# A change to a kernel

A Trainium2 kernel in raw Bass. Each change is traced through the code before it is run; then its result is given, and at the end why.

## The inputs

The reference program's inputs, by name, type and shape:

~~~text
L0_attn_x: float32 [16, 256, 128]
L0_attn_gamma: float32 [1, 1, 128]
L0_attn_beta: float32 [1, 1, 128]
L0_attn_w_qkv: float32 [128, 384]
L0_attn_w_out: float32 [128, 128]
L0_attn_b_out: float32 [128]
L0_ffn_gate_w: float32 [8, 128]
L0_ffn_w1: float32 [8, 128, 128]
L0_ffn_w2: float32 [8, 128, 128]
L0_ffn_w3: float32 [8, 128, 128]
L0_ffn_sw1: float32 [128, 128]
L0_ffn_sw2: float32 [128, 128]
L0_ffn_sw3: float32 [128, 128]
L0_ffn_expert_bias: float32 [8]
L1_attn_Wq: float32 [128, 1024]
L1_attn_Wk: float32 [128, 1024]
L1_attn_Wv: float32 [128, 1024]
L1_attn_Wo: float32 [1024, 128]
L1_attn_Kq: float32 [16, 64, 64]
L1_attn_Kk: float32 [16, 64, 64]
L1_ffn_Wqkv: float32 [6, 128, 3072]
L1_ffn_q_scale: float32 [6, 64]
L1_ffn_k_scale: float32 [6, 64]
L1_ffn_Wo: float32 [6, 1024, 128]
L1_ffn_ln_g: float32 [6, 128]
L1_ffn_ln_b: float32 [6, 128]
L1_ffn_W1: float32 [6, 128, 682]
L1_ffn_b1: float32 [6, 682]
L1_ffn_W2: float32 [6, 341, 128]
L1_ffn_b2: float32 [6, 128]
~~~

## The kernel

This version passes the check below. Parts that the changes do not touch are left out, as marked.

~~~python
from contextlib import ExitStack
import numpy as np
import concourse.bass as bass
from concourse import mybir
F32 = mybir.dt.float32
F32R = mybir.dt.float32r
BF16 = mybir.dt.bfloat16
I32 = mybir.dt.int32
ACT = mybir.ActivationFunctionType
ALU = mybir.AluOpType
AX = mybir.AxisListType
P = 128
D = 128
NBLK = 32
NSEQ = 16
SEQ = 256
H = 16
HD = 64
INNER = H * HD
PAIRS = H // 2
DEPTH = 6
WIN = 32
FH = 341
FT = [(0, 128), (128, 128), (256, 85)]
# ... lines 25 to 31 stand in the diff
def norm_stats(nc, ctx, X, tag, residual=None):
    def sb(name, shape):
        return ctx.enter_context(nc.sbuf_tensor(name + tag, shape, F32))
    mean = sb("mean", [P, NBLK])
    rstd = sb("rstd", [P, NBLK])
    with ExitStack() as inner:
        def sem(name):
            return inner.enter_context(nc.semaphore(name + tag))
        st = inner.enter_context(nc.sbuf_tensor("lst" + tag, [P, NBLK, 6], F32))
        mv = inner.enter_context(nc.sbuf_tensor("lmv" + tag, [P, NBLK, 2], F32))
# ... lines 42 to 48 stand in the diff
        powered = sem("powered")
        block = inner.enter_context(nc.Block())
        parts = [slice(0, NBLK // 2), slice(NBLK // 2, NBLK)]
        @block.vector
        def _(dve):
            dve.memset(half[:], -0.5).then_inc(half_set, 1)
            if residual is not None:
                for part in parts:
                    dve.tensor_tensor(X[:, part], X[:, part], residual[:, part], ALU.add).then_inc(with_residual, 1)
            for a, part in enumerate(parts):
                if residual is not None:
                    dve.wait_ge(with_residual, a + 1)
# ... lines 61 to 68 left out
                dve.tensor_scalar(ve[:, part], mv[:, part, 1], EPS_LN, None, ALU.add).then_inc(kept, 1)
                dve.tensor_copy(mean[:, part], mv[:, part, 0])
        @block.gpsimd
        def _(pool):
            pool.wait_ge(half_set, 1)
            for a, part in enumerate(parts):
                pool.wait_ge(kept, a + 1)
# ... lines 76 to 78 left out
def norm_stage(nc, X, tag, residual=None):
    with ExitStack() as ctx:
        mean, rstd = norm_stats(nc, ctx, X, tag, residual)
        applied = ctx.enter_context(nc.semaphore("applied" + tag))
        block = ctx.enter_context(nc.Block())
        @block.vector
        def _(dve):
            for b in range(NBLK):
                dve.tensor_scalar(X[:, b], X[:, b], mean[:, b:b + 1], rstd[:, b:b + 1],
                                  ALU.subtract, ALU.mult).then_inc(applied, 1)
def linear_stage(nc, X, c, w):
    with ExitStack() as ctx:
        def sb(name, shape, dt=F32):
            return ctx.enter_context(nc.sbuf_tensor(name, shape, dt))
        counters = []
        def sem(name):
            counters.append(ctx.enter_context(nc.semaphore(name)))
            return counters[-1]
        def psum(name):
            return ctx.enter_context(nc.psum_tensor(name, [P, 512], F32))
# ... lines 99 to 117 left out
        oT = sb("a_oT", [P, GS, SEQ])
# ... lines 119 to 122 left out
        loaded = ctx.enter_context(nc.semaphore("a_loaded"))
        normed = sem("a_normed")
# ... lines 125 to 143 left out
        def _(sp):
# ... lines 145 to 150 left out
            sp.dma_start(bout[:], w["b_out"].rearrange("(o d) -> o d", o=1).to_broadcast([P, D])).then_inc(loaded, 16)
# ... lines 152 to 271 left out
def expert_stage(nc, X, c, w):
    NE = 8
    with ExitStack() as ctx:
        def sb(name, shape, dt=F32):
            return ctx.enter_context(nc.sbuf_tensor(name, shape, dt))
        counters = []
        def sem(name):
            counters.append(ctx.enter_context(nc.semaphore(name)))
            return counters[-1]
        def psum(name):
            return ctx.enter_context(nc.psum_tensor(name, [P, 512], F32))
# ... lines 283 to 294 left out
        first = sb("e_first", [P, NBLK])
# ... lines 296 to 323 left out
        mixed = sem("e_mixed")
# ... lines 325 to 490 left out
def feature_stage(nc, X, c, w):
    with ExitStack() as ctx:
        def sb(name, shape, dt=F32):
            return ctx.enter_context(nc.sbuf_tensor(name, shape, dt))
        counters = []
        def sem(name):
            counters.append(ctx.enter_context(nc.semaphore(name)))
            return counters[-1]
        def psum(name, n=512):
            return ctx.enter_context(nc.psum_tensor(name, [P, n], F32))
# ... lines 501 to 507 left out
        raw = sb("g_raw", [P, 2, 2, INNER])
# ... lines 509 to 513 left out
        V = sb("g_V", [P, 2, 2, H, HD + 1])
        qT = sb("g_qT", [P, 2, H, SEQ])
        kT = sb("g_kT", [P, 2, H, SEQ])
        at = sb("g_at", [P, 2, 3 * P])
# ... lines 518 to 520 left out
        oT = sb("g_oT", [P, PAIRS, SEQ])
        sco = [psum("g_sco0"), psum("g_sco1")]
        tur = psum("g_tur")
        wop = tur
        acc = [psum("g_acc0"), psum("g_acc1")]
        gen = psum("g_gen")
        trn = [psum("g_trn0"), psum("g_trn1")]
# ... lines 528 to 533 left out
        proj_drained = sem("g_proj_drained")
        turn_full = sem("g_turn_full")
        turn_kept = sem("g_turn_kept")
# ... lines 537 to 545 left out
        mixed = sem("g_mixed")
        z_kept = sem("g_z_kept")
        z_recip = sem("g_z_recip")
        head_out = sem("g_head_out")
# ... lines 550 to 567 left out
        def _(pe):
# ... lines 569 to 591 left out
            def scores(n, par, h, first):
                N = n * H + h
                if h == 0:
                    pe.wait_ge(turn_kept, count(n * F_TURN + F_TURN))
                    pe.wait_ge(proj_drained, count(n * F_PROJ + F_PROJ))
                if not (first and h < 2):
                    pe.wait_ge(masked, count(N - 1))
                s = sco[h % 2]
                pe.matmul(s[:, 0:SEQ], kT[:, par, h, 0:P], qT[:, par, h], start=True, stop=True)
                pe.matmul(s[:, SEQ:SEQ + P], kT[:, par, h, P:SEQ], qT[:, par, h, P:SEQ],
                          start=True, stop=True).then_inc(scored, 1)
            def mix(n, par, h, first=False):
                N = n * H + h
                pe.wait_ge(masked, count(N + 1))
                if h % 2 == 0 and not (first and h < 4):
                    pe.wait_ge(head_out, count(n * PAIRS + h // 2 - 1))
                a, o = at[:, h % 2], (h % 2) * 130
                bank = acc[h // 2 % 2]
                pe.matmul(bank[:, o:o + 65], a[:, 0:P], V[:, par, 0, h], start=True, stop=True)
                pe.matmul(bank[:, o + 65:o + 130], a[:, P:SEQ], V[:, par, 0, h], start=True, stop=False)
                pe.matmul(bank[:, o + 65:o + 130], a[:, SEQ:SEQ + P], V[:, par, 1, h],
                          start=False, stop=True).then_inc(mixed, 1)
# ... lines 614 to 714 left out
            def heads(n, par, first=False, ahead=2):
                for h in range(H):
                    if ahead >= 1:
                        project(n + 1, 1 - par, h)
                    if ahead >= 2:
                        project(n + 2, par, h - H)
                    if ahead >= 1:
                        exponentials(n + 1, h)
                    if ahead >= 2:
                        exponentials(n + 2, h - H)
                    if h in F_OUT_TURN_STEPS:
                        drain_out(n, F_OUT_TURN_STEPS.index(h))
                    if h + H in F_OUT_TURN_STEPS and not first:
                        drain_out(n - 1, F_OUT_TURN_STEPS.index(h + H))
# ... lines 729 to 746 left out
        def _(dve):
# ... lines 748 to 786 left out
            def mask(n, h, first):
                N = n * H + h
# ... lines 789 to 791 left out
                dve.tensor_tensor(at[:, h % 2], sco[h % 2][:, 0:3 * P], tri[:], ALU.mult).then_inc(masked, 1)
            def drain_pair(n, r, first=False):
                Q = n * PAIRS + r
                dve.wait_ge(mixed, count(n * H + 2 * r + 2))
# ... lines 796 to 804 left out
                dve.tensor_tensor(on[:, :, 2 * r:2 * r + 2].rearrange("p k h d -> p h k d"), a[:, :, :, 0:HD],
                                  zi.rearrange("p (h k) -> p h k", h=2)[:, :, :, None].to_broadcast([P, 2, 2, HD]),
                                  ALU.mult).then_inc(head_out, 1)
# ... lines 808 to 811 left out
            def heads(n, par, first=False, ahead=2):
                for h in range(H):
                    if (h - F_DRAIN_LAG) % 2 == 0:
                        if h >= F_DRAIN_LAG:
                            drain_pair(n, (h - F_DRAIN_LAG) // 2, first)
                        elif not first:
                            drain_pair(n - 1, PAIRS + (h - F_DRAIN_LAG) // 2)
# ... lines 819 to 829 left out
            dve.memset(V[:].rearrange("p a k h d -> p (a k h) d")[:, :, HD:HD + 1], 1.0).then_inc(ones_set, 1)
            dve.wait_ge(loaded, LOADED)
            for j in range(4):
# ... lines 833 to 835 left out
                dve.tensor_copy(to[:, :, a], sco[a][:].rearrange("p (r f) -> p r f", f=HD)).then_inc(fold_kept, 1)
# ... lines 837 to 895 left out
PROJ = 13
TURN = 8
NEWTON = 11
PROJ_ORDER = [(k, part, a) for k in range(2) for part in range(2) for a in range(2)] \
# ... lines 900 to 906 stand in the diff
LAST_STEP = 29
# ... lines 908 to 914 left out
SCORE_STEPS = (0, 8)
HIGHEST_STEPS = (4, 12)
# ... lines 917 to 923 stand in the diff
SPLIT_STEPS = (6, 8, 10)
ROWS = 16
def slot_index(n, slot, head=False, tail=False):
    if slot < 9:
        return n * PROJ + (slot if head else slot - 4 if slot < 5 else slot - 2)
    return (n + 1) * PROJ - 4 + (slot - 9 if tail else (5, 6, 11, 12)[slot - 9])
def slot_place(slot, head=False, tail=False):
    if slot < 9:
        return slot if head or slot < 5 else slot + 2
    return slot - 9 if tail else (5, 6, 11, 12)[slot - 9]
def slot_qkv(k, part):
    return 1 + PROJ_ORDER.index((k, part, 1))
# ... lines 936 to 942 stand in the diff
        counters = []
        def sem(name):
            counters.append(ctx.enter_context(nc.semaphore(name)))
            return counters[-1]
        wqkv_hi = sb("wqkv_hi", [P, 3 * INNER], F32R)
        wqkv_lo = sb("wqkv_lo", [P, 3 * INNER], F32R)
# ... lines 949 to 956 left out
        b2 = sb("b2", [P, D])
# ... lines 958 to 960 left out
        mask = sb("mask", [P, 512], BF16)
        identb = sb("identb", [P, P], BF16)
# ... lines 963 to 969 stand in the diff
        wqkv = spare[:, 0:3 * INNER]
# ... lines 971 to 973 left out
        rs = sb("rs", [P, 4 * H])
# ... lines 975 to 989 stand in the diff
            return ap if len(shape) == 1 else ap.rearrange("p (a n) -> p a n", a=shape[0])
        mask32 = within(0, 512)
        xs4 = within(0, 4, D)
        xn = within(512, 4, D)
# ... lines 994 to 1005 left out
        def psum(name, banks=1):
            shape = [P, 512] if banks == 1 else [P, banks, 512]
            return ctx.enter_context(nc.psum_tensor(name, shape, F32))
        sco = psum("sco", 2)
        acc = [psum("acc0"), psum("acc1")]
        wop = psum("wop")
        gen0 = psum("gen0")
        trn = psum("trn")
        aux = psum("aux")
        gate_ps, up_ps, out_ps = [sco[:, 0], sco[:, 1]], [acc[0][:], acc[1][:]], aux
# ... lines 1016 to 1018 left out
        const_in = ctx.enter_context(nc.semaphore("const_in"))
        wqkv_in = ctx.enter_context(nc.semaphore("wqkv_in"))
        attn_w_in = ctx.enter_context(nc.semaphore("attn_w_in"))
# ... lines 1022 to 1027 stand in the diff
        w1_high = sem("w1_high")
        w1_low = sem("w1_low")
# ... lines 1030 to 1034 left out
        proj_drained = sem("proj_drained")
        turn_full = sem("turn_full")
        turn_kept = sem("turn_kept")
# ... lines 1038 to 1046 left out
        lowered = sem("lowered")
        exped = sem("exped")
# ... lines 1049 to 1055 stand in the diff
        attn_added = sem("attn_added")
        f_staged = sem("f_staged")
# ... lines 1058 to 1077 left out
        def _(sp):
# ... lines 1079 to 1081 left out
            sp.dma_start(mask32, c["mask"]).then_inc(const_in, 16)
            def load_attn(l):
                sp.wait_ge(rotated, count(l * NSEQ * 4))
                sp.wait_ge(const_in, 32)
                sp.dma_start(wqkv, w["Wqkv"][bass.ds(l, 1)].rearrange("o d n -> (o d) n")).then_inc(wqkv_in, 16)
                sp.wait_ge(tables, count(l))
                sp.wait_ge(const_in, 32)
                sp.dma_start(qks[:, 0], w["q_scale"][bass.ds(l, 1)].to_broadcast([P, HD])).then_inc(attn_w_in, 16)
                sp.dma_start(qks[:, 1], w["k_scale"][bass.ds(l, 1)].to_broadcast([P, HD])).then_inc(attn_w_in, 16)
                sp.wait_ge(projected, count(l * NSEQ))
                sp.wait_ge(const_in, 32)
                sp.dma_start(wo[:], w["Wo"][bass.ds(l, 1)].rearrange("o (r p) n -> p (o r) n", p=P)).then_inc(attn_w_in, 16)
            def load_ffn(l):
                sp.wait_ge(f_added, count(l * 8))
                sp.wait_ge(const_in, 32)
                sp.dma_start(w1[:], w["W1"][bass.ds(l, 1)].rearrange("o d n -> (o d) n")).then_inc(ffn_w_in, 16)
                sp.dma_start(w2[:, 0:2], w["W2"][bass.ds(l, 1), 0:256].rearrange("o (r p) n -> p (o r) n", p=P)).then_inc(ffn_w_in, 16)
                sp.dma_start(w2[0:85, 2], w["W2"][bass.ds(l, 1), 256:FH].rearrange("o p n -> (o p) n")).then_inc(ffn_w_in, 16)
                sp.dma_start(b1[:], w["b1"][bass.ds(l, 1)].rearrange("o p t -> (o p) t")).then_inc(ffn_w_in, 16)
                sp.dma_start(lng[:], w["ln_g"][bass.ds(l, 1)].rearrange("o (p i) -> (o p) i", i=1)).then_inc(ffn_w_in, 16)
# ... lines 1102 to 1118 stand in the diff
                pe.matmul(to, a_hi, b_lo, start=True, stop=False)
                pe.matmul(to, a_lo, b_hi, start=False, stop=False)
                return pe.matmul(to, a_hi, b_hi, start=False, stop=True)
            def project(n, par, step, single=False, head=False, tail=False):
# ... lines 1123 to 1126 left out
                gen = gen_of(place, single)
                at = slot_index(n, slot, head, tail)
                pe.wait_ge(proj_drained, count(at if single or place < 2 else at - 1))
                if slot == 0:
                    pe.wait_ge(staged, count(n + 1))
                    for k in range(2):
                        t = pe.transpose(gen[:, k * P:(k + 1) * P], xs[:, k], c["ident"][:])
                else:
                    k, part, a = PROJ_ORDER[slot - 1]
                    at = part * INNER + a * 512
# ... lines 1137 to 1154 stand in the diff
                    pe.wait_ge(lowered, count(N))
                    for hp in range(2):
                        pe.matmul(sco[:, hp], identb[:], mask[:], start=True, stop=True)
                r = 4 * o + j
                for k in range(2):
                    for g in range(4):
                        q = k * P + g * WIN
                        back = 0 if q == 0 else WIN
                        at = (2 * j + k) * HD + WIN - back
# ... lines 1164 to 1192 stand in the diff
                    pe.wait_ge(head_out, count(4 * n + 4))
                    pe.wait_ge(attn_added, count(n))
                for r in range(PAIRS):
                    t = pe.matmul(wop[:, k * P:(k + 1) * P], oT[:, r, k * P:(k + 1) * P], wo[:, r],
                                  start=(r == 0), stop=(r == PAIRS - 1))
                if k == 1:
# ... lines 1199 to 1220 stand in the diff
                    pe.wait_ge(attn_w_in, (l + 1) * ATTN_W)
                    pe.wait_ge(wqkv_high, count(l + 1))
                    pe.wait_ge(wqkv_low, count(l + 1))
                project(n + 1, 1, step - STEPS, True)
                project(n, 0, step, True, head=True)
                turn_qk(n, 0, step)
            def attention(l):
# ... lines 1228 to 1234 stand in the diff
                heads(n + NSEQ - 2, 0, ahead=1)
                heads(n + NSEQ - 1, 1, ahead=0)
                for step in range(STEPS, LAST_STEP + 1):
                    attend(n + NSEQ - 1, 1, step, tail=True)
# ... lines 1239 to 1254 left out
            def f_hidden(m, t):
                at, rows = FT[t]
# ... lines 1257 to 1265 left out
                split_product(gate_ps[t % 2][0:rows, :], w1_hi[:, FH + at:FH + at + rows],
                              w1_lo[:, FH + at:FH + at + rows], xnT_hi[:], xnT_lo[:]).then_inc(f_gate, 1)
# ... lines 1268 to 1287 left out
            def layer(l, last):
                attention(l)
                pe.wait_ge(attn_added, count((l + 1) * NSEQ))
                pe.wait_ge(ffn_w_in, (l + 1) * FFN_W)
                pe.wait_ge(w1_high, count(l + 1))
                pe.wait_ge(w1_low, count(l + 1))
                f_in(8 * l)
                f_return(8 * l)
                f_norm(8 * l)
                if last:
                    with pe.Fori(0, 7) as g:
                        feed(l, g, True, False)
                    feed(l, 7, False, False)
                else:
                    for g in range(8):
                        feed(l, g, g < 7, True)
            pe.wait_ge(filled, count(FILLED))
# ... lines 1305 to 1311 left out
        def _(act):
            def project(n, par, step, single=False, first=False, head=False, tail=False):
# ... lines 1314 to 1316 left out
                gen = gen_of(slot_place(slot, head, tail), single)
                act.wait_ge(proj_full, count(slot_index(n, slot, head, tail) + 1))
                if slot == 0:
                    act.activation(xT_hi[0:64, par, 0:SEQ], gen[0:64, 0:SEQ], ACT.Copy)
                    act.activation(xT_hi[64:128, par, 1:SEQ + 1], gen[64:128, 0:SEQ], ACT.Copy).then_inc(x_high, 1)
                else:
# ... lines 1323 to 1360 stand in the diff
                cols = slice(piece * INNER, (piece + 1) * INNER)
                t = act.activation(wqkv_hi[:, cols], wqkv[:, cols], ACT.Copy)
                if piece == 2:
                    t.then_inc(wqkv_high, 1)
            def split_w1(l):
                act.wait_ge(ffn_w_in, (l + 1) * FFN_W)
                act.activation(w1_hi[:], w1[:], ACT.Copy).then_inc(w1_high, 1)
            def heads(n, par, first=False, ahead=2, split=None):
                for h in range(STEPS):
                    if not first:
                        attend(n - 1, h + STEPS)
                    attend(n, h)
                    if ahead >= 2:
# ... lines 1374 to 1387 stand in the diff
                heads(n, 0, first=True)
                with act.Fori(0, NSEQ // 2 - 2) as i:
# ... lines 1390 to 1426 left out
            def layer(l, last):
                act.preload_act_table(ACT.Exp)
                attention(l, last)
                act.preload_act_table(ACT.Gelu)
                act.wait_ge(attn_added, count((l + 1) * NSEQ))
                act.wait_ge(ffn_w_in, (l + 1) * FFN_W)
                f_shift(8 * l)
                f_affine(8 * l)
                if last:
                    with act.Fori(0, 7) as g:
                        feed(l, g, True, False)
                    feed(l, 7, False, False)
                else:
                    for g in range(8):
                        feed(l, g, g < 7, True)
            act.wait_ge(filled, count(DVE_FILLS))
            act.activation(xT_hi[64:128, :, 0], zero[64:128, 0:2], ACT.Copy)
            act.activation(xT_lo[64:128, :, 0], zero[64:128, 0:2], ACT.Copy).then_inc(filled, 1)
# ... lines 1445 to 1453 left out
        def _(dve):
            def heads_of(ap):
                return ap.rearrange("p (h d) -> p h d", d=HD)
            def reduce_sq(n, k, part, head):
                j = 2 * k + part
                dve.wait_ge(proj_drained, count(slot_index(n, slot_qkv(k, part), head) + 1))
# ... lines 1460 to 1471 left out
            def inverse(n):
                at = n * NEWTON
                dve.wait_ge(reduced, count(n * 4 + 4))
                dve.tensor_scalar(hx[:], ss[:], 1e-24, 0.5, ALU.max, ALU.mult).then_inc(newton, 1)
                dve.wait_ge(newton, count(at + 1))
                dve.tensor_scalar(seed[:].bitcast(I32), hx[:].bitcast(I32), 1, None,
                                  ALU.arith_shift_right).then_inc(newton, 1)
                dve.wait_ge(newton, count(at + 2))
# ... lines 1480 to 1482 left out
                for i in range(3):
                    dve.wait_ge(newton, count(at + 3 + 3 * i))
                    dve.tensor_tensor(na[:], rs[:], hx[:], ALU.mult).then_inc(newton, 1)
                    dve.wait_ge(newton, count(at + 4 + 3 * i))
                    dve.scalar_tensor_tensor(out=na[:], in0=na[:], scalar=-1.0, in1=rs[:],
                                             op0=ALU.mult, op1=ALU.mult).then_inc(newton, 1)
                    dve.wait_ge(newton, count(at + 5 + 3 * i))
                    dve.scalar_tensor_tensor(out=rs[:], in0=na[:], scalar=1.5, in1=rs[:],
                                             op0=ALU.add, op1=ALU.mult).then_inc(newton if i < 2 else inv_norm, 1)
            def project(n, par, step, head=False):
                if step == PROJ_STEPS[0]:
                    low_x(n, par)
                for j in range(4):
# ... lines 1496 to 1499 left out
                        cosine(n, par, k, part)
                    if step == ADD_STEPS[j]:
# ... lines 1502 to 1514 stand in the diff
                dve.wait_ge(exped, count(N + 1))
# ... lines 1516 to 1536 stand in the diff
                dve.tensor_tensor(x, x, wop[:, 0:SEQ].rearrange("p (k d) -> p k d", k=2),
                                  ALU.add).then_inc(attn_added, 1)
# ... lines 1539 to 1557 stand in the diff
                    if ahead >= 1:
                        project(n + 1, 1 - par, h)
            def low_x(n, par):
# ... lines 1561 to 1563 left out
                dve.tensor_tensor(xT_lo[64:128, par, 1:SEQ + 1], gen0[64:128, 0:SEQ],
                                  xT_hi[64:128, par, 1:SEQ + 1].bitcast(F32), ALU.subtract).then_inc(proj_drained, 1)
            def make_tables(l):
                dve.wait_ge(attn_w_in, (l + 1) * ATTN_W)
# ... lines 1568 to 1578 left out
            def prepare(l, step):
                n = l * NSEQ
                project(n + 1, 1, step - STEPS)
                project(n, 0, step, head=True)
            def attention(l):
# ... lines 1584 to 1590 stand in the diff
                heads(l, NSEQ - 2, 0, ahead=1)
                heads(l, NSEQ - 1, 1, ahead=0)
                for step in range(STEPS, LAST_STEP + 1):
                    attend(n + NSEQ - 1, step, l, NSEQ - 1)
# ... lines 1595 to 1645 left out
            def layer(l, last):
                attention(l)
                dve.wait_ge(ffn_w_in, (l + 1) * FFN_W)
                f_stat(8 * l)
                f_normal(8 * l)
                f_low_part(8 * l)
                if last:
                    with dve.Fori(0, 7) as g:
                        feed(l, g, True, False)
                    feed(l, 7, False, False)
                else:
                    for g in range(8):
                        feed(l, g, g < 7, True)
                        if g == 0:
                            make_tables(l + 1)
            dve.memset(half[:], -0.5).then_inc(filled, 1)
# ... lines 1662 to 1668 stand in the diff
            make_tables(0)
            for step in range(FIRST_STEP, STEPS):
                prepare(0, step)
            dve.wait_ge(x_kept, 16)
            if DEPTH > 1:
                with dve.Fori(0, DEPTH - 1) as l:
                    layer(l, last=False)
            layer(DEPTH - 1, last=True)
        @block.gpsimd
        def _(pool):
            def sine(n, par, k, part, first, head):
                j = n * 4 + 2 * k + part
                pool.wait_ge(proj_drained, count(slot_index(n, slot_qkv(k, part), head) + 1))
# ... lines 1682 to 1689 left out
            def scale(n, par, k, part):
# ... lines 1691 to 1694 left out
                at = (2 * k + part) * H
                pool.tensor_tensor(x, x, rs[:, at:at + H][:, :, None].to_broadcast([P, H, HD]),
                                   ALU.mult).then_inc(rotated, 1)
            def stage(l, s):
                if isinstance(s, int):
                    if s > 0:
                        pool.wait_ge(proj_full, count(slot_index(l * NSEQ + s - 1, 0, head=s == 1) + 1))
                    pool.tensor_tensor(xs[:], X[:, 2 * s:2 * s + 2], zero[:, None, :].to_broadcast([P, 2, D]),
                                       ALU.add).then_inc(staged, 1)
                else:
                    pool.wait_ge(proj_full, count(slot_index(l * NSEQ + s - 1, 0) + 1))
# ... lines 1706 to 1715 left out
            def normalise(n, o):
                N = 2 * n + o
                pool.wait_ge(recips, count(N + 1))
                pool.tensor_tensor(E[:, o], E[:, o], rden[:, o][:, :, None].to_broadcast([P, ROWS, HD]),
                                   ALU.mult).then_inc(normed, 1)
            def attend(n, step):
                for o in range(2):
                    if step == NORM_STEPS[o]:
                        normalise(n, o)
            def heads(l, s, par, first=False, ahead=2):
                for h in range(STEPS):
                    if not first:
                        attend(l * NSEQ + s - 1, h + STEPS)
                    attend(l * NSEQ + s, h)
                    if ahead >= 2:
                        project(l, s + 2, par, h - STEPS)
                    if ahead >= 1:
                        project(l, s + 1, 1 - par, h)
# ... lines 1734 to 1742 left out
            def f_stage(l, g):
# ... lines 1744 to 1746 left out
                if isinstance(g, int):
                    pool.tensor_tensor(xs4, x, zero[:, None, :].to_broadcast([P, 4, D]), ALU.add).then_inc(f_staged, 1)
# ... lines 1749 to 1752 left out
                pool.tensor_tensor(x, x, b2[:, None, :].to_broadcast([P, 4, D]), ALU.add).then_inc(f_bias, 1)
# ... lines 1754 to 1760 left out
            def layer(l, last):
# ... lines 1762 to 1774 left out
                pool.wait_ge(ffn_w_in, (l + 1) * FFN_W)
# ... lines 1776 to 1784 left out
            pool.wait_ge(filled, count(FILLED))
# ... lines 1786 to 1793 left out
def network(nc, c, w, out):
    with ExitStack() as ctx:
        X = ctx.enter_context(nc.sbuf_tensor("X", [P, NBLK, D], F32))
        ident = ctx.enter_context(nc.sbuf_tensor("ident", [P, P], F32))
        x_in = ctx.enter_context(nc.semaphore("x_in"))
        x_out = ctx.enter_context(nc.semaphore("x_out"))
        with nc.Block() as block:
            @block.sync
            def _(sp):
# ... lines 1803 to 1805 left out
                sp.dma_start(ident[:], c["ident"]).then_inc(x_in, 16)
                sp.wait_ge(x_in, 16 * (NSEQ + 1))
        c = dict(c, ident=ident)
        def part(prefix):
            return {k[len(prefix):]: v for k, v in w.items() if k.startswith(prefix)}
        linear_stage(nc, X, c, part("L0_attn_"))
        norm_stage(nc, X, "_n0")
        expert_stage(nc, X, c, part("L0_ffn_"))
        norm_stage(nc, X, "_n1")
# ... lines 1815 to 1823 stand in the diff
                for s in range(NSEQ):
                    sp.dma_start(out[s].rearrange("(k p) d -> p k d", p=P),
                                 X[:, 2 * s:2 * s + 2, :]).then_inc(x_out, 16)
                sp.wait_ge(x_out, 16 * NSEQ)
def shape_constants():
    f = np.float32
    half = np.arange(0, HD, 2, dtype=f)
# ... lines 1831 to 1833 left out
    base = (half + f(0.4 * HD)) / f(1.4 * HD)
# ... lines 1835 to 1837 left out
    for part, s in enumerate((scale, f(1.0) / scale)):
# ... lines 1839 to 1844 left out
    mask = np.stack([near & ((j >= WIN) | (g > 0)), near], 1)
    mask = np.tile(np.where(mask, f(0.0), f(NEG)).reshape(P, 2 * HD), (1, 4))
    j = np.arange(P)[None, :]
    upper = (i <= j).astype(f)
    return {
# ... lines 1850 to 1854 left out
        "rank8": np.tile(np.arange(8, 0, -1, dtype=f), (P, 1)),
    }
def laid_out(inputs):
    a = {k: np.asarray(v) for k, v in inputs.items()}
    turn = {"L0_ffn_gate_w": (1, 0), "L0_ffn_sw1": (1, 0), "L0_ffn_sw2": (1, 0), "L0_ffn_sw3": (1, 0),
            "L0_ffn_w1": (2, 0, 1), "L0_ffn_w2": (2, 0, 1), "L0_ffn_w3": (2, 0, 1)}
    for k, axes in turn.items():
# ... lines 1862 to 1867 stand in the diff
        for t, (at, rows) in enumerate(FT):
            tiles[:, :rows, 3 * side + t] = b1[:, FH * side + at:FH * side + at + rows]
    a["L1_ffn_b1"] = tiles
    return {k: np.ascontiguousarray(v) for k, v in a.items()}
# ... lines 1872 to 1885 left out
~~~

## The check

Each version is built for the chip and then run in the instruction-level simulator with its race detector on. The run must end, and the outputs must be finite and agree with the reference within bounds. A version can fail by a data race, a semaphore race, a deadlock, NaN or inf, wrong values, a read of memory that it has not written, or a refusal by the build. The simulator fills memory that was never written with NaN and refuses most reads of bytes that still belong to an earlier tile.

## Change 1, to the kernel above

~~~diff
--- before.py
+++ after.py
@@ -25,7 +25,7 @@
 EPS_LN = 1e-5
 NEG = -1.0e30
 MAGIC = float(np.array([0x5EF759DF], np.uint32).view(np.float32)[0])
-DVE_FILLS = 7
+DVE_FILLS = 8
 FILLED = DVE_FILLS + 1
 def count(n):
     return n + 1
@@ -42,7 +42,7 @@
         ve = inner.enter_context(nc.sbuf_tensor("lve" + tag, [P, NBLK], F32))
         half = inner.enter_context(nc.sbuf_tensor("lhalf" + tag, [P, NBLK], F32))
         half_set = sem("half_set")
-        with_residual = sem("with_residual")
+        with_residual = None if residual is None else sem("with_residual")
         stats = sem("stats")
         means = sem("means")
         kept = sem("kept")
@@ -900,7 +900,7 @@
     + [(0, 2, 0), (1, 2, 0), (0, 2, 1), (1, 2, 1)]
 PROJ_STEPS = (-15, -14, -13, -12, -11, -9, -8, -7, -6, 5, 6, 13, 14)
 TURN_ORDER = [(0, 0, 0), (0, 1, 0), (1, 0, 0), (1, 1, 0), (0, 0, 1), (0, 1, 1), (1, 0, 1), (1, 1, 1)]
-TURN_STEPS = (4, 5, 7, 9, 10, 12, 13, 15)
+TURN_STEPS = (4, 5, 7, 9, 12, 13, 14, 15)
 TURNED_FOR = (4, 8)
 STEPS = 16
 FIRST_STEP = -16
@@ -917,7 +917,7 @@
 EXP_STEPS = (5, 13)
 TOTAL_STEPS = (7, 15)
 NORM_STEPS = (9, 17)
-SCATTER_STEPS = (10, 18)
+FLIP_STEPS = (10, 18)
 MIX_STEPS = (14, 22)
 DRAIN_STEPS = (16, 24)
 OUT_STEPS = (27, 28)
@@ -936,7 +936,7 @@
 def beside_feed(g, t):
     at = FIRST_STEP + 5 * (g - 1) + (0, 1, 3)[t]
     return () if g == 0 else range(min(at, STEPS), min(at + (1, 2, 2)[t], STEPS))
-def deep_stage(nc, X, c, w, kept, qT):
+def deep_stage(nc, X, c, w, kept, raw):
     with ExitStack() as ctx:
         def sb(name, shape, dt=F32):
             return ctx.enter_context(nc.sbuf_tensor(name, shape, dt))
@@ -963,7 +963,6 @@
         xs = sb("xs", [P, 2, D])
         xT_hi = sb("xT_hi", [P, 2, SEQ + 1], F32R)
         xT_lo = sb("xT_lo", [P, 2, SEQ + 1], F32R)
-        raw = sb("raw", [P, 2, 2, 2, INNER])
         spare = sb("spare", [P, 4 * INNER])
         t2 = spare[:, 0:2 * INNER].rearrange("p (a n) -> p a n", a=2)
         sq = spare[:, 2 * INNER:4 * INNER].rearrange("p (a n) -> p a n", a=2)
@@ -975,15 +974,17 @@
         na = sb("na", [P, 4 * H])
         magic = sb("magic", [P, 4 * H])
         half = sb("half", [P, 4])
-        V = sb("V", [P, 2, 2, INNER])
-        kT = sb("kT", [P, 2, PAIRS, SEQ])
+        V = sb("V", [P, 2, INNER])
+        Vw = sb("Vw", [P, 2, 2, 4, INNER // 2])
+        qT = sb("qT", [P, PAIRS, SEQ])
+        kT = sb("kT", [P, PAIRS, SEQ])
         mx = sb("mx", [P, ROWS])
         den = sb("den", [P, 2, ROWS])
         rden = sb("rden", [P, 2, ROWS])
-        prT = sb("prT", [P, 2, ROWS, P + WIN])
+        E = sb("E", [P, 2, ROWS, HD])
         room = sb("room", [P, 4096])
         oT = room[:, 0:PAIRS * SEQ].rearrange("p (r t) -> p r t", t=SEQ)
-        E = room[:, PAIRS * SEQ:4096].rearrange("p (o s j) -> p o s j", o=2, s=ROWS)
+        prT = room[:, PAIRS * SEQ:4096].rearrange("p (o s t) -> p o s t", o=2, t=P)
         def within(start, *shape):
             size = int(np.prod(shape))
             ap = room[:, start:start + size]
@@ -1022,6 +1023,7 @@
         ffn_w_in = ctx.enter_context(nc.semaphore("ffn_w_in"))
         x_kept = ctx.enter_context(nc.semaphore("x_kept"))
         x_back = ctx.enter_context(nc.semaphore("x_back"))
+        v_moved = [ctx.enter_context(nc.semaphore("v_moved0")), ctx.enter_context(nc.semaphore("v_moved1"))]
         filled = sem("filled")
         wqkv_high = sem("wqkv_high")
         wqkv_low = sem("wqkv_low")
@@ -1049,7 +1051,8 @@
         totalled = sem("totalled")
         recips = sem("recips")
         normed = sem("normed")
-        scattered = sem("scattered")
+        p_turned = sem("p_turned")
+        p_kept = sem("p_kept")
         mixed = sem("mixed")
         head_out = sem("head_out")
         projected = sem("projected")
@@ -1102,17 +1105,35 @@
                 sp.dma_start(lnb[:], w["ln_b"][bass.ds(l, 1)].rearrange("o (p i) -> (o p) i", i=1)).then_inc(ffn_w_in, 16)
                 sp.dma_start(b2[:], w["b2"][bass.ds(l, 1)].to_broadcast([P, D])).then_inc(ffn_w_in, 16)
             sp.dma_start(kept, X[:].rearrange("p b d -> p (b d)")).then_inc(x_kept, 16)
-            load_attn(0)
-            load_ffn(0)
+            def move_v(n, par, tail=False):
+                sp.wait_ge(proj_drained, count(slot_index(n, PROJ - 1, False, tail) + 1))
+                for hp in range(2):
+                    v = V[:, :, hp * 512:hp * 512 + 512]
+                    own, back = 64 * hp + WIN, 64 * hp
+                    for g in range(4):
+                        sp.dma_start(Vw[own:own + WIN, par, :, g], v[g * WIN:g * WIN + WIN]).then_inc(v_moved[par], 16)
+                    for g in range(1, 4):
+                        sp.dma_start(Vw[back:back + WIN, par, :, g], v[g * WIN - WIN:g * WIN]).then_inc(v_moved[par], 16)
+                    sp.dma_start(Vw[back:back + WIN, par, 1, 0], v[P - WIN:P, 0]).then_inc(v_moved[par], 16)
+            def layer(l):
+                load_attn(l)
+                move_v(l * NSEQ, 0)
+                load_ffn(l)
+                move_v(l * NSEQ + 1, 1)
+                with sp.Fori(1, NSEQ // 2 - 1) as i:
+                    move_v(l * NSEQ + 2 * i, 0)
+                    move_v(l * NSEQ + 2 * i + 1, 1)
+                move_v(l * NSEQ + NSEQ - 2, 0)
+                move_v(l * NSEQ + NSEQ - 1, 1, True)
+            layer(0)
             if DEPTH > 1:
                 with sp.Fori(1, DEPTH) as l:
-                    load_attn(l)
-                    load_ffn(l)
+                    layer(l)
             sp.wait_ge(attn_added, count(DEPTH * NSEQ))
             sp.wait_ge(x_kept, 16)
-            sp.dma_start(qT[:].rearrange("p a r t -> p (a r t)"), kept).then_inc(x_back, 16)
+            sp.dma_start(raw[:, 0].rearrange("p k a n -> p (k a n)"), kept).then_inc(x_back, 16)
             sp.wait_ge(x_back, 16)
-        WQKV, ATTN_W, FFN_W = 16, 48, 112
+        WQKV, ATTN_W, FFN_W, V_MOVES = 16, 48, 112, 256
         @block.tensor
         def _(pe):
             def split_product(to, a_hi, a_lo, b_hi, b_lo):
@@ -1137,18 +1158,20 @@
                     t = split_product(gen[:], xT_hi[:, par, k * P:(k + 1) * P], xT_lo[:, par, k * P:(k + 1) * P],
                                       wqkv_hi[:, at:at + 512], wqkv_lo[:, at:at + 512])
                 t.then_inc(proj_full, 1)
-            def turn_qk(n, par, step):
+            def turn_qk(n, par, step, among=False):
                 if step not in TURN_STEPS:
                     return
                 slot = TURN_STEPS.index(step)
                 k, part, a = TURN_ORDER[slot]
                 pe.wait_ge(turn_kept, count(n * TURN + slot))
+                if among:
+                    pe.wait_ge(p_kept, count(4 * n - 4 + (0 if slot < 4 else 2)))
                 pe.wait_ge(rotated, count(n * 4 + 2 * k + part + 1))
                 for r in range(4):
                     at = (4 * a + r) * P
                     t = pe.transpose(trn[:, r * P:(r + 1) * P], raw[:, par, k, part, at:at + P], c["ident"][:])
                 t.then_inc(turn_full, 1)
-            def scores(n, par, o, j):
+            def scores(n, o, j):
                 N = 2 * n + o
                 if j == 0:
                     pe.wait_ge(turn_kept, count(n * TURN + TURNED_FOR[o]))
@@ -1164,29 +1187,40 @@
                         for hp in range(2):
                             lo = 64 * hp
                             t = pe.matmul(sco[g * WIN:g * WIN + WIN, hp, at:at + back + WIN],
-                                          qT[lo:lo + 64, par, r, q:q + WIN], kT[lo:lo + 64, par, r, q - back:q + WIN],
+                                          qT[lo:lo + 64, r, q:q + WIN], kT[lo:lo + 64, r, q - back:q + WIN],
                                           start=False, stop=True, skip_group_check=True)
                 if j == 3:
                     t.then_inc(scored, 1)
-            def mix(n, par, o, j, first, tail):
+            def turn_p(n, o, jj, tail):
                 N = 2 * n + o
-                b = j // 2
-                if j == 0:
-                    pe.wait_ge(scattered, count(N + 1))
-                    pe.wait_ge(proj_drained, count(slot_index(n, PROJ - 1, False, tail) + 1))
-                if j % 2 == 0 and not (first and o == 0):
-                    pe.wait_ge(head_out, count(2 * N + b - 1))
-                base = SEQ * (j % 2)
+                if jj == 0:
+                    pe.wait_ge(normed, count(N + 1))
+                pe.wait_ge(p_kept, count(2 * N + jj))
+                pe.wait_ge(turn_kept, count((n + 1) * TURN + (0 if tail else 4 if o == 0 else TURN)))
+                e = E[:, o].rearrange("p (s h) j -> p s (h j)", h=2)
+                for i in range(4):
+                    t = pe.transpose(trn[:, i * P:(i + 1) * P], e[:, 4 * jj + i], c["ident"][:])
+                t.then_inc(p_turned, 1)
+            def mix(n, par, o, jj, first, tail):
+                N = 2 * n + o
+                if jj == 0:
+                    pe.wait_ge(v_moved[par], (n - par) * (V_MOVES // 2) + V_MOVES)
+                    if not (first and o == 0):
+                        pe.wait_ge(head_out, count(2 * N))
+                pe.wait_ge(p_kept, count(2 * N + jj + 1))
+                pe.matmul(acc[0][:, jj * SEQ:jj * SEQ + 2], identb[:], mask[:, 0:2], start=True, stop=True)
                 for k in range(2):
-                    for hp in range(2):
-                        lo, h, s = 64 * hp, 8 * o + 2 * j + hp, 8 * hp + 2 * j + k
-                        if k == 0:
-                            t = pe.matmul(acc[b][lo:lo + 64, base:base + P + WIN], V[:, par, 0, h * HD:(h + 1) * HD],
-                                          prT[:, o, s, :], start=True, stop=True)
-                        else:
-                            t = pe.matmul(acc[b][lo:lo + 64, base + P:base + SEQ], V[:, par, 1, h * HD:(h + 1) * HD],
-                                          prT[:, o, s, 0:P], start=False, stop=True, skip_group_check=True)
-                if j % 2 == 1:
+                    for g in range(4):
+                        at = jj * SEQ + k * P + g * WIN
+                        for jp in range(2):
+                            j = 2 * jj + jp
+                            for hp in range(2):
+                                lo = 64 * hp
+                                t = pe.matmul(acc[hp][64 * jp:64 * jp + 64, at:at + WIN],
+                                              Vw[lo:lo + 64, par, k, g, (4 * o + j) * HD:(4 * o + j + 1) * HD],
+                                              prT[lo:lo + 64, o, 2 * j + k, g * WIN:g * WIN + WIN],
+                                              start=True, stop=True, skip_group_check=True)
+                if jj == 1:
                     t.then_inc(mixed, 1)
             def out_product(n, k):
                 if k == 0:
@@ -1199,22 +1233,24 @@
                     t.then_inc(projected, 1)
             def attend(n, par, step, first=False, tail=False):
                 for o in range(2):
-                    if 0 <= step - MIX_STEPS[o] < 4:
+                    if 0 <= step - FLIP_STEPS[o] < 2:
+                        turn_p(n, o, step - FLIP_STEPS[o], tail)
+                    if 0 <= step - MIX_STEPS[o] < 2:
                         mix(n, par, o, step - MIX_STEPS[o], first, tail)
                     if 0 <= step - SCORE_STEPS[o] < 4:
-                        scores(n, par, o, step - SCORE_STEPS[o])
+                        scores(n, o, step - SCORE_STEPS[o])
                 if step in OUT_STEPS:
                     out_product(n, OUT_STEPS.index(step))
-            def heads(n, par, first=False, second=False, ahead=2):
+            def heads(n, par, first=False, ahead=2):
                 for h in range(STEPS):
                     if not first:
-                        attend(n - 1, 1 - par, h + STEPS, second)
+                        attend(n - 1, 1 - par, h + STEPS)
                     attend(n, par, h, first, ahead == 0)
                     if ahead >= 2:
                         project(n + 2, par, h - STEPS)
                     if ahead >= 1:
                         project(n + 1, 1 - par, h, tail=ahead == 1)
-                        turn_qk(n + 1, 1 - par, h)
+                        turn_qk(n + 1, 1 - par, h, among=True)
             def prepare(l, step):
                 n = l * NSEQ
                 if step == FIRST_STEP:
@@ -1228,7 +1264,7 @@
                 pe.wait_ge(f_added, count(l * 8))
                 n = l * NSEQ
                 heads(n, 0, first=True)
-                heads(n + 1, 1, second=True)
+                heads(n + 1, 1)
                 with pe.Fori(1, NSEQ // 2 - 1) as i:
                     heads(n + 2 * i, 0)
                     heads(n + 2 * i + 1, 1)
@@ -1323,38 +1359,45 @@
                     k, part, a = PROJ_ORDER[slot - 1]
                     cols = slice(a * 512, a * 512 + 512)
                     if part == 2:
-                        act.activation(V[:, par, k, cols], gen[:], ACT.Copy).then_inc(proj_drained, 1)
+                        if slot == 9 and not first:
+                            act.wait_ge(v_moved[1 - par], (n + par) * (V_MOVES // 2))
+                        act.activation(V[:, k, cols], gen[:], ACT.Copy).then_inc(proj_drained, 1)
                     else:
                         act.activation(raw[:, par, k, part, cols], gen[:], ACT.Copy)
                         if a == 0 and not (first and k == 0):
                             act.wait_ge(reduced, count(n * 4 + 2 * k + part - 1))
                         act.activation(sq[:, part, cols], gen[:], ACT.Square).then_inc(proj_drained, 1)
-            def keep_turn(n, par, step):
+            def keep_turn(n, step):
                 if step not in TURN_STEPS:
                     return
                 slot = TURN_STEPS.index(step)
                 k, part, a = TURN_ORDER[slot]
                 act.wait_ge(turn_full, count(n * TURN + slot + 1))
-                act.activation((qT, kT)[part][:, par, 4 * a:4 * a + 4, k * P:(k + 1) * P],
+                act.activation((qT, kT)[part][:, 4 * a:4 * a + 4, k * P:(k + 1) * P],
                                trn[:].rearrange("p (r t) -> p r t", t=P), ACT.Copy).then_inc(turn_kept, 1)
             def exps(n, o):
                 N = 2 * n + o
                 act.wait_ge(lowered, count(N + 1))
                 e = E[:, o].rearrange("p s j -> p (s j)")
                 act.activation(e, e, ACT.Exp).then_inc(exped, 1)
-            def drain_mix(n, o, b):
-                act.wait_ge(mixed, count(4 * n + 2 * o + b + 1))
-                if o == 0 and b == 0:
+            def keep_p(n, o, jj):
+                act.wait_ge(p_turned, count(4 * n + 2 * o + jj + 1))
+                act.activation(prT[:, o, 4 * jj:4 * jj + 4].rearrange("p s t -> p (s t)"), trn[:],
+                               ACT.Copy).then_inc(p_kept, 1)
+            def drain_mix(n, o, hp):
+                act.wait_ge(mixed, count(2 * n + o + 1))
+                if o == 0 and hp == 0:
                     act.wait_ge(projected, count(n))
-                r = 4 * o + 2 * b
-                act.activation(oT[:, r:r + 2, :].rearrange("p r t -> p (r t)"), acc[b][:], ACT.Copy).then_inc(head_out, 1)
+                r = 4 * o + 2 * hp
+                act.activation(oT[:, r:r + 2, :].rearrange("p r t -> p (r t)"), acc[hp][:], ACT.Copy).then_inc(head_out, 1)
             def attend(n, step):
                 for o in range(2):
                     if step == EXP_STEPS[o]:
                         exps(n, o)
-                    for b in range(2):
-                        if step == DRAIN_STEPS[o] + 2 * b:
-                            drain_mix(n, o, b)
+                    if 0 <= step - FLIP_STEPS[o] < 2:
+                        keep_p(n, o, step - FLIP_STEPS[o])
+                    if 0 <= step - DRAIN_STEPS[o] < 2:
+                        drain_mix(n, o, step - DRAIN_STEPS[o])
             def split_wqkv(l, piece):
                 if piece == 0:
                     act.wait_ge(wqkv_in, (l + 1) * WQKV)
@@ -1374,14 +1417,14 @@
                         project(n + 2, par, h - STEPS)
                     if ahead >= 1:
                         project(n + 1, 1 - par, h, tail=ahead == 1)
-                        keep_turn(n + 1, 1 - par, h)
+                        keep_turn(n + 1, h)
                     if ahead == 0 and split is not None and h in SPLIT_STEPS:
                         split_wqkv(split, SPLIT_STEPS.index(h))
             def prepare(l, step, first=False):
                 n = l * NSEQ
                 project(n + 1, 1, step - STEPS, True)
                 project(n, 0, step, True, first, head=True)
-                keep_turn(n, 0, step)
+                keep_turn(n, step)
             def attention(l, last):
                 act.wait_ge(f_added, count(l * 8))
                 n = l * NSEQ
@@ -1502,13 +1545,18 @@
                         add_parts(n, par, k, part)
                 if step == NEWTON_STEP:
                     inverse(n)
-            def highest(n, o):
+            def highest(n, o, first):
                 N = 2 * n + o
                 dve.wait_ge(scored, count(N + 1))
                 s = sco[:].rearrange("p b (c j) -> p (b c) j", j=HD)
                 dve.tensor_reduce(mx[:], s, AX.X, ALU.max).then_inc(maxed, 1)
                 dve.wait_ge(maxed, count(N + 1))
-                dve.tensor_tensor(E[:, o], s, mx[:][:, :, None].to_broadcast([P, ROWS, HD]),
+                if not (first and o == 0):
+                    dve.wait_ge(p_turned, count(2 * N - 2))
+                s = sco[:].rearrange("p h (s j) -> p h s j", j=HD)
+                m = mx[:].rearrange("p (h s) -> p h s", h=2)
+                dve.tensor_tensor(E[:, o].rearrange("p (s h) j -> p h s j", h=2), s,
+                                  m[:, :, :, None].to_broadcast([P, 2, ROWS // 2, HD]),
                                   ALU.subtract).then_inc(lowered, 1)
             def totals(n, o):
                 N = 2 * n + o
@@ -1516,21 +1564,6 @@
                 dve.tensor_reduce(den[:, o], E[:, o], AX.X, ALU.add).then_inc(totalled, 1)
                 dve.wait_ge(totalled, count(N + 1))
                 dve.reciprocal(rden[:, o], den[:, o]).then_inc(recips, 1)
-            def scatter(n, o, b, first):
-                N = 2 * n + o
-                if b == 1:
-                    dve.wait_ge(normed, count(N + 1))
-                    if not first:
-                        dve.wait_ge(mixed, count(2 * N - 2))
-                    for g in range(4):
-                        q = slice(g * WIN, g * WIN + WIN)
-                        dve.transpose(prT[q, o, :, q], E[q, o, :, WIN:2 * WIN])
-                else:
-                    for g in range(1, 4):
-                        q, before = slice(g * WIN, g * WIN + WIN), slice(g * WIN - WIN, g * WIN)
-                        dve.transpose(prT[before, o, :, q], E[q, o, :, 0:WIN])
-                    dve.transpose(prT[P - WIN:P, o, 0:ROWS:2, P:P + WIN],
-                                  E[0:WIN, o, 1:ROWS:2, 0:WIN]).then_inc(scattered, 1)
             def add_attn(n, l, s):
                 dve.wait_ge(projected, count(n + 1))
                 x = X[:, bass.ds(2 * s, 2), :]
@@ -1539,19 +1572,16 @@
             def attend(n, step, l, s, first=False):
                 for o in range(2):
                     if step == HIGHEST_STEPS[o]:
-                        highest(n, o)
+                        highest(n, o, first)
                     if step == TOTAL_STEPS[o]:
                         totals(n, o)
-                    for b in range(2):
-                        if step == SCATTER_STEPS[o] + 1 - b:
-                            scatter(n, o, b, first)
                 if step == LAST_STEP:
                     add_attn(n, l, s)
-            def heads(l, s, par, first=False, second=False, ahead=2):
+            def heads(l, s, par, first=False, ahead=2):
                 n = l * NSEQ + s
                 for h in range(STEPS):
                     if not first:
-                        attend(n - 1, h + STEPS, l, s - 1, second)
+                        attend(n - 1, h + STEPS, l, s - 1)
                     attend(n, h, l, s, first)
                     if ahead >= 2:
                         project(n + 2, par, h - STEPS)
@@ -1584,7 +1614,7 @@
                 dve.wait_ge(f_added, count(l * 8))
                 n = l * NSEQ
                 heads(l, 0, 0, first=True)
-                heads(l, 1, 1, second=True)
+                heads(l, 1, 1)
                 with dve.Fori(1, NSEQ // 2 - 1) as i:
                     heads(l, 2 * i, 0)
                     heads(l, 2 * i + 1, 1)
@@ -1662,7 +1692,8 @@
             dve.memset(xT4[64:128, :, 0:1], 0.0).then_inc(filled, 1)
             dve.memset(zero[:], 0.0).then_inc(filled, 1)
             dve.memset(magic[:], MAGIC).then_inc(filled, 1)
-            dve.memset(prT[:], 0.0).then_inc(filled, 1)
+            for hp in range(2):
+                dve.memset(Vw[64 * hp:64 * hp + WIN, :, 0, 0], 0.0).then_inc(filled, 1)
             dve.wait_ge(const_in, 32)
             dve.tensor_copy(mask[:], mask32).then_inc(filled, 1)
             dve.tensor_copy(identb[:], c["ident"][:]).then_inc(filled, 1)
@@ -1815,9 +1846,9 @@
         feature_stage(nc, X, c, part("L1_attn_"))
         norm_stage(nc, X, "_n2")
         kept = nc.dram_tensor("x_before_deep", (P, NBLK * D), F32).ap()
-        qT = ctx.enter_context(nc.sbuf_tensor("qT", [P, 2, PAIRS, SEQ], F32))
-        deep_stage(nc, X, c, part("L1_ffn_"), kept, qT)
-        norm_stage(nc, X, "_n3", residual=qT[:].rearrange("p a r t -> p (a r t)").rearrange("p (b d) -> p b d", d=D))
+        raw = ctx.enter_context(nc.sbuf_tensor("raw", [P, 2, 2, 2, INNER], F32))
+        deep_stage(nc, X, c, part("L1_ffn_"), kept, raw)
+        norm_stage(nc, X, "_n3", residual=raw[:, 0].rearrange("p k a n -> p (k a n)").rearrange("p (b d) -> p b d", d=D))
         with nc.Block() as block:
             @block.sync
             def _(sp):
@@ -1862,6 +1893,10 @@
         a[k] = a[k].transpose(axes)
     a["L1_attn_WqT"] = a.pop("L1_attn_Wq").T
     a["L1_attn_WkT"] = a.pop("L1_attn_Wk").T
+    v = a["L1_ffn_Wqkv"][:, :, 2 * INNER:].reshape(DEPTH, D, PAIRS, 2, HD).transpose(0, 1, 3, 2, 4)
+    a["L1_ffn_Wqkv"] = np.concatenate([a["L1_ffn_Wqkv"][:, :, :2 * INNER], v.reshape(DEPTH, D, INNER)], 2)
+    o = a["L1_ffn_Wo"].reshape(DEPTH, 2, 2, 2, 2, HD, D).transpose(0, 1, 4, 2, 3, 5, 6)
+    a["L1_ffn_Wo"] = o.reshape(DEPTH, INNER, D)
     b1 = a["L1_ffn_b1"]
     tiles = np.zeros((DEPTH, P, 6), b1.dtype)
     for side in range(2):
~~~

### Trace

1. Inventory.
- Constants: `DVE_FILLS` 7→8; `with_residual` only exists with a residual; `TURN_STEPS` becomes 4,5,7,9,12,13,14,15; `FLIP_STEPS` replaces `SCATTER_STEPS`.
- SBUF: `raw` comes from outside; `V`, `qT`, `kT` become single; `Vw` is new; `E` gets its own tensor; `prT` moves into `room`.
- Semaphores: `v_moved[2]`, `p_turned`, `p_kept` in, `scattered` out.
- SP: `move_v`, 16 DMAs per sequence, and a new load order; the final reload goes to `raw[:, 0]`.
- PE: `turn_qk` gets `among`, `turn_p` is new through bank `trn`, `mix` is rewritten into `acc`.
- ACT: waits before draining `V`, `keep_p`, new `drain_mix`. DVE: `highest` writes a permuted `E`, `scatter` goes, two `Vw` memsets.
- Host: Wqkv value columns and Wo rows are permuted.

2. Fills. DVE increments `filled` at half, xT4, zero, magic, two `Vw`, mask, identb: 8. ACT adds one, so `FILLED` 9 is exact. The memset covers partitions 0-31 and 64-95 at k=0, g=0, both parities.

3. Space, in floats. Before: V 4096 + qT 4096 + kT 4096 + prT 5120 = 17408. After: V 2048 + Vw 8192 + qT 2048 + kT 2048 + E 2048 = 16384. `raw` is 8192 either way. Smaller during the deep stage. Semaphores: +4−1 = 3 in the deep stage, and the four norms without a residual lose one each. `raw` does not collide with the name `g_raw`.

4. Are all `Vw` bytes written before `mix` reads them? Own rows 64hp+32.. receive g=0..3 for both k. Back rows receive g=1..3 for both k, and k=1, g=0 from `v[P - WIN:P, 0]`. The hole k=0, g=0 is the memset. DMAs: 2·(4+3+1) = 16, times 16 = 256 = `V_MOVES`. Shapes are [32,2,512] and [32,512] on both sides. Partitions lie in dim 0 only.

5. `v_moved` thresholds. `mix` waits `(n - par) * 128 + 256`: n=0→256, n=1→256, n=2→512, n=15→2048; each is the full total of its parity. The Trainium skill's DMA page warns that two DMAs in flight on one semaphore can fill each other's count. Within one move only the full sum is awaited. Can move n+2 start before move n ends? ACT waits before V(n)'s slot 9: `(n + par) * 128`. For n=1 that is 256 on parity 0, for n=2 256 on parity 1, for n=16 2048 on parity 1. So every move ends before the next V is drained, hence before the next move. `PROJ_ORDER[8]` is (0,2,0), so slot 9 is the first V write.

6. Can SP's `proj_drained` threshold be met by another increment? Slot 12 has index 13n+21; DVE's `low_x` also increments this semaphore, for slot 0 of a later frame. PE waits `count(at)` in full for place < 2, and slot 0 has place 0, so index 13n+22 is not even computed until slot 12 is drained. Tail: (n+1)·13−1, followed by a head slot 0 under the same rule. No foreign increment fits.

7. Is `Vw[par]` overwritten while `mix(n-2)` reads? mix(n-2, o=1) runs at steps 22, 23, which is h=6,7 of heads(n-1). V(n) slots 11, 12 are at steps 13, 14 of the same heads. ACT's `drain_mix(n-2, 1, ..)` waits `mixed` at h=8,9 before draining slots 11, 12, and SP waits on slot 12. Ordered by semaphores. Frame 15 with tail uses the same steps; frame 16 is prepared after attention.

8. SP order as a deadlock source. `load_attn(l)` awaits rotated 64l, tables l, projected 16l, all reachable from layer l−1. `move_v(16l)` needs only the preparation. `load_ffn(l)` needs f_added 8l, the end of the previous FFN, which takes nothing from it. `move_v(16l+1)` then serves mix(16l+1), far later. `load_attn(l+1)` follows the move of frame 15, whose V is drained in heads(14); ACT splits weights at heads(15) step 6. No cycle appears.

9. Bank `trn` is shared. PE in heads(n): h=2,3 turn_p(n-1,1); h=4,5,7,9 slots 0-3 of n+1; h=10,11 turn_p(n,0); h=12-15 slots 4-7. Waits: turn_p o=0 needs turn_kept (n+1)·8+4; o=1 needs (n+1)·8+8; tail n=15 needs 128. `among` for m=n+1: p_kept 4m−4 for slots 0-3, 4m−2 for 4-7. m=1: 0 and 2; m=15: 56 and 58. ACT runs keep_p and keep_turn at the same steps in the same order. Every reuse of the bank follows its copy out.

10. Single `qT`/`kT`. Slots 0-3 write rows 0-3 from h=4; scores(n,0) read them at h=0..3. Slots 4-7 write rows 4-7 from h=12; scores(n,1) read them at h=8..11. ACT waits `turn_full` from a transpose issued after those matmuls, and the TensorE page says matmuls complete in program order. The old step 10 would have collided; 12 does not.

11. `E` and `prT` reuse. `highest` waits p_turned 2N−2, i.e. both turns of (n−1, o); N=1→0, N=2→2. Normalise preceded those turns through `normed`. keep_p(n,o) waits for a transpose that PE issues after mix(n−1,o), so `prT` is free. In `room`, ACT's attention starts with `f_added` 8l, covering FFN readers; the FFN's left-out writers cannot be inspected in full, though FFN input depends on `attn_added`, after all prT reads.

12. Values. `mx` is h-major; `m` is viewed (h s); `E` is stored (s h) j. den, rden and normalise all use E's own order. The transpose of `(h j)` puts hp·64+j on partitions: 0-31 back, 32-63 own, matching `Vw`. Operands have three free dims, as legal for tensor_tensor, with one PSUM input. Host V columns are hp, pair, d; column (4o+j)·64 inside half hp is head 2(4o+j)+hp. At k=0, g=0 masked probabilities are 0 against zeroed rows.

13. Output. acc[hp], partition 64jp+d, column jj·256+t. Drained to oT row 4o+2hp+jj, so the wo order is (o,hp,jj,jp,d). Host reshape (o,jj,jp,hp,d) transposed with axis 4 moved forward gives exactly that. `mixed` counts one per N, head_out two: mix awaits 2N, out_product 4n+4.

14. PSUM in `mix`. Row tile lo=0 writes only acc[0], lo=64 only acc[1], so the PSUM page's warning about different row tiles in one bank is respected. Every product is start=True with no accumulation, so cleared bits harm nothing. The dummy writes acc[0] columns jj·256..+1, after the head_out wait, and k=0, g=0 of both jp overwrites them. All 512 columns and 128 partitions of both banks are filled: 2·2·4·32 columns.

15. Residual. `raw[:, 0]` holds 2·2·1024 = 4096 floats, equal to `kept`. The DMA follows attn_added 96; every turn of raw precedes that, and x_back is awaited before norm `_n3`.

16. Weighing. No place ends in a fault. The riskiest new access is the DMA write into `Vw` beside PE reads two frames back, closed by ACT's `act.wait_ge(mixed, count(2 * n + o + 1))` ahead of the V drain that SP awaits. Left over are hidden FFN lines and the builder's view of the small dummy product. The forecast is a pass.

Verdict before the run: it passes the check (chance of passing: 85 in 100).

### Result

The version passed the check. It also gave the right result on a Trainium2 chip.

## Why change 1 passed

A near version deadlocked:

~~~text
DeadlockException: Deadlock detected!
simulate(): machine quiescent with 13 timeline(s) still parked — deadlock:
  Core 0: SP waits for ACT, ACT waits for SP.
  The program has branches, so an instruction said to be still to come may never run.
  Core 0: SP is stuck at I-6246 (DMACopy, kernel.py:1114): proj_drained (Sem205) is 28 and must be >= 36. ACT I-13301 (Activation, kernel.py:1368) adds 1 on each pass of its loop, and ACT is stuck in that loop at I-13340; 133 more instructions would add to it.
[cut]
~~~

From that version to this one:

~~~diff
--- before.py
+++ after.py
@@ -1209,4 +1209,5 @@
                         pe.wait_ge(head_out, count(2 * N))
                 pe.wait_ge(p_kept, count(2 * N + jj + 1))
+                pe.matmul(acc[0][:, jj * SEQ:jj * SEQ + 2], identb[:], mask[:, 0:2], start=True, stop=True)
                 for k in range(2):
                     for g in range(4):
@@ -1360,5 +1361,5 @@
                     if part == 2:
                         if slot == 9 and not first:
-                            act.wait_ge(v_moved[1 - par], (n - 1 + par) * (V_MOVES // 2) + V_MOVES * par)
+                            act.wait_ge(v_moved[1 - par], (n + par) * (V_MOVES // 2))
                         act.activation(V[:, k, cols], gen[:], ACT.Copy).then_inc(proj_drained, 1)
                     else:
~~~

The easiest place to break is the single `V` buffer. ACT may write V(n) only after all 16 DMAs of the previous move have read V(n-1), and SP starts move n only after V(n) is complete. The line that keeps this right is `act.wait_ge(v_moved[1 - par], (n + par) * (V_MOVES // 2))`. For n=1 it asks 256 of `v_moved[0]`, exactly what move 0 gives; for n=2 it asks 256 of `v_moved[1]`.

The near version asked `(n - 1 + par) * (V_MOVES // 2) + V_MOVES * par`. At n=1, par=1 that is 128 + 256 = 384, while move 0 gives only 256. More would come from move 2, behind move 1 in SP's order, and move 1 needs V(1). The other line that differs, the dummy product in `mix`, waits on no semaphore and increments none, so it has no part in this deadlock.

The message agrees. SP needs 36, which is `count(35)`: slot 12 of frame 1 has index 34. The value 28 means 27 increments, and slot 9 of frame 1 has index 27, so likely ACT is parked just before that drain. At n=2 the old formula asks 128, half of move 1, so V could be overwritten while DMAs read it (not run). The deciding rule comes from the code's counts; the DMA page adds that only the full count means landed data.

The trace in hindsight. The forecast was right. Step 5 decided it: thresholds 256 at n=1, 256 at n=2 and 2048 at n=16 recount correctly, and each equals the full total of its parity. Step 6's index 13n+21 gives 34 for frame 1, which agrees with the 36 in the message. Step 8 looked for a cycle through SP's order and found none; it did not trace ACT's wait, but step 5's numbers cover it. The pass settles for the checker the doubts about hidden FFN lines left in steps 11 and 16; the right result on the chip supports it.

To carry over. When a double buffer becomes a single one emptied by DMAs counted on two alternating semaphores, compute the writer's threshold for the first frame of each parity: it must equal the full sum of the moves already issuable on that semaphore, neither more (a cycle) nor less (an early overwrite).
